# Per-block layer-2 statistics spread over the MLP steps, the second half of the next graph's first layernorm moved later, and the matching Vector and Pool reordering

A Trainium2 kernel in raw Bass, reviewed for correctness before it was run.

## The reference

~~~python
import numpy as np
import jax
import jax.numpy as jnp
def _softmax(x, axis=-1):
    return jax.nn.softmax(x, axis=axis)
def _gelu(x):
    return jax.nn.gelu(x, approximate=True)
def _silu(x):
    return jax.nn.silu(x)
def _sigmoid(x):
    return jax.nn.sigmoid(x)
def _layernorm(x, axis=-1, eps=1e-05):
    m = jnp.mean(x, axis=axis, keepdims=True)
    v = jnp.var(x, axis=axis, keepdims=True)
    return (x - m) / jnp.sqrt(v + eps)
def _scatter_add(tgt, idx, src, axis=0):
    return tgt.at[idx].add(src)
def _segment_sum(src, seg, n):
    return jax.ops.segment_sum(src, seg, n)
kernel_name = 'mk_adj_preln_d4_adj_r2_6491fc'
def setup_inputs(seed: int=0):
    np.random.seed(seed)
    _w = jnp.asarray
    def _rec_inputs():
        import jax
        import jax.numpy as jnp
        _gk = jax.random.key(seed)
        x = -8.015e-05 + 0.9999 * jax.random.normal(jax.random.fold_in(_gk, 1), (8, 1024, 128), jnp.float32)
        _w = (1.0 + jnp.arange(1024, dtype=jnp.float32)) ** (-0.5)
        _w = _w / _w.mean()
        _pij = jnp.clip(0.00195312 * _w[:, None] * _w[None, :], 0.0, 1.0)
        _a = jax.random.uniform(jax.random.fold_in(_gk, 2), (8, 1024, 1024)) < _pij
        _a = jnp.logical_or(_a, jnp.swapaxes(_a, -1, -2))
        _a = jnp.logical_or(_a, jnp.eye(1024, dtype=bool))
        _af = _a.astype(jnp.float32)
        _af = _af * jax.random.uniform(jax.random.fold_in(_gk, 3), (8, 1024, 1024), jnp.float32, 0.05, 0.999837)
        adj = _af
        return (x, adj)
    x, adj = _rec_inputs()
    def _L0_gnn_setup():
        import jax, jax.numpy as jnp
        import numpy as np
        GROUPS = [list(range(25)), [0, 1, 2, 3, 4, 5, 6, 7, 8], [0, 9, 10, 11, 12, 13, 14], [6, 7, 8, 12, 13, 14], [3, 4, 5, 9, 10, 11]]
        B, N, D_IN, D_HID = (4096, 25, 128, 256)
        def _graph_conv(x, adj, W, b):
            n = adj.shape[-1]
            A = adj + jnp.eye(n, dtype=adj.dtype)
            deg = jnp.sum(A, axis=-1)
            deg_safe = jnp.where(deg == 0, 1.0, deg)
            dinv = jnp.where(deg == 0, 0.0, deg_safe ** (-0.5))
            norm_adj = dinv[:, :, None] * A * dinv[:, None, :]
            support = jnp.einsum('bnd,de->bne', x, W)
            out = jnp.einsum('bnm,bme->bne', norm_adj, support) + b
            return jax.nn.relu(out)
        key = jax.random.key(seed)
        ks = jax.random.split(key, 7)
        s1 = float(np.sqrt(6.0 / (D_IN + D_HID)))
        s2 = float(np.sqrt(6.0 / (D_HID + D_IN)))
        return {'x': jax.random.normal(ks[0], (B, N, D_IN), dtype=jnp.float32), 'adj': jax.random.uniform(ks[1], (B, N, N), dtype=jnp.float32), 'W1': jax.random.uniform(ks[2], (5, D_IN, D_HID), jnp.float32, -s1, s1), 'b1': jnp.zeros((5, D_HID), dtype=jnp.float32), 'W2': jax.random.uniform(ks[3], (5, D_HID, D_IN), jnp.float32, -s2, s2), 'b2': jnp.zeros((5, D_IN), dtype=jnp.float32), 'fusion_w': jnp.ones((5,), dtype=jnp.float32)}
    _L0_gnn_all = _L0_gnn_setup()
    _L0_gnn_in = {k: v for k, v in _L0_gnn_all.items() if k in ('W1', 'b1', 'W2', 'b2', 'fusion_w')}
    del _L0_gnn_all
    def _L1_gnn_setup():
        import jax, jax.numpy as jnp
        import numpy as np
        B, N, D, H = (8, 1024, 128, 512)
        RMS_EPS = 1e-06
        def _rmsnorm(h, w, eps=RMS_EPS):
            var = jnp.mean(jnp.square(h), axis=-1, keepdims=True)
            return h * jax.lax.rsqrt(var + eps) * w
        key = jax.random.key(seed)
        ks = jax.random.split(key, 5)
        x = jax.random.normal(ks[0], (B, N, D), dtype=jnp.float32)
        adjacency = jax.random.uniform(ks[1], (B, N, N), dtype=jnp.float32)
        epsilon = jnp.zeros((), dtype=jnp.float32)
        W1 = jax.random.normal(ks[2], (D, H), dtype=jnp.float32) * (1.0 / np.sqrt(D))
        b1 = jnp.zeros((H,), dtype=jnp.float32)
        rms_weight = jnp.ones((H,), dtype=jnp.float32)
        W2 = jax.random.normal(ks[3], (H, D), dtype=jnp.float32) * (1.0 / np.sqrt(H))
        b2 = jnp.zeros((D,), dtype=jnp.float32)
        return {'x': x, 'adjacency': adjacency, 'epsilon': epsilon, 'W1': W1, 'b1': b1, 'rms_weight': rms_weight, 'W2': W2, 'b2': b2}
    _L1_gnn_all = _L1_gnn_setup()
    _L1_gnn_in = {k: v for k, v in _L1_gnn_all.items() if k in ('epsilon', 'W1', 'b1', 'rms_weight', 'W2', 'b2')}
    del _L1_gnn_all
    def _L2_gnn_setup():
        import jax, jax.numpy as jnp
        import numpy as np
        LN_EPS = 1e-05
        key = jax.random.key(seed)
        k1, k2, k3, k4 = jax.random.split(key, 4)
        B, N, F, O = (8, 1024, 128, 128)
        x = jax.random.normal(k1, (B, N, F), dtype=jnp.float32)
        adj = jax.random.uniform(k2, (B, N, N), dtype=jnp.float32)
        gamma = jnp.ones((F,), jnp.float32)
        beta = jnp.zeros((F,), jnp.float32)
        W_self = jax.random.normal(k3, (F, O), dtype=jnp.float32) * (1.0 / np.sqrt(F))
        W_neigh = jax.random.normal(k4, (F, O), dtype=jnp.float32) * (1.0 / np.sqrt(F))
        return {'x': x, 'adj': adj, 'gamma': gamma, 'beta': beta, 'W_self': W_self, 'W_neigh': W_neigh}
    _L2_gnn_all = _L2_gnn_setup()
    _L2_gnn_in = {k: v for k, v in _L2_gnn_all.items() if k in ('gamma', 'beta', 'W_self', 'W_neigh')}
    del _L2_gnn_all
    def _L3_gnn_setup():
        import jax, jax.numpy as jnp
        import numpy as np
        B, N, F_IN, F_OUT = (8, 1024, 128, 128)
        key = jax.random.key(seed)
        k1, k2, k3, k4 = jax.random.split(key, 4)
        node_features = jax.random.normal(k1, (B, N, F_IN), dtype=jnp.float32)
        adj_matrix = jax.random.uniform(k2, (B, N, N), dtype=jnp.float32)
        lim = 1.0 / np.sqrt(F_IN)
        W = jax.random.uniform(k3, (F_OUT, F_IN), minval=-lim, maxval=lim, dtype=jnp.float32)
        b = jax.random.uniform(k4, (F_OUT,), minval=-lim, maxval=lim, dtype=jnp.float32)
        return {'node_features': node_features, 'adj_matrix': adj_matrix, 'W': W, 'b': b}
    _L3_gnn_all = _L3_gnn_setup()
    _L3_gnn_in = {k: v for k, v in _L3_gnn_all.items() if k in ('W', 'b')}
    del _L3_gnn_all
    return {'x': x, 'adj': adj, 'L0_gnn_W1': _L0_gnn_in['W1'], 'L0_gnn_b1': _L0_gnn_in['b1'], 'L0_gnn_W2': _L0_gnn_in['W2'], 'L0_gnn_b2': _L0_gnn_in['b2'], 'L0_gnn_fusion_w': _L0_gnn_in['fusion_w'], 'L1_gnn_epsilon': _L1_gnn_in['epsilon'], 'L1_gnn_W1': _L1_gnn_in['W1'], 'L1_gnn_b1': _L1_gnn_in['b1'], 'L1_gnn_rms_weight': _L1_gnn_in['rms_weight'], 'L1_gnn_W2': _L1_gnn_in['W2'], 'L1_gnn_b2': _L1_gnn_in['b2'], 'L2_gnn_gamma': _L2_gnn_in['gamma'], 'L2_gnn_beta': _L2_gnn_in['beta'], 'L2_gnn_W_self': _L2_gnn_in['W_self'], 'L2_gnn_W_neigh': _L2_gnn_in['W_neigh'], 'L3_gnn_W': _L3_gnn_in['W'], 'L3_gnn_b': _L3_gnn_in['b']}
def reference(x, adj, L0_gnn_W1, L0_gnn_b1, L0_gnn_W2, L0_gnn_b2, L0_gnn_fusion_w, L1_gnn_epsilon, L1_gnn_W1, L1_gnn_b1, L1_gnn_rms_weight, L1_gnn_W2, L1_gnn_b2, L2_gnn_gamma, L2_gnn_beta, L2_gnn_W_self, L2_gnn_W_neigh, L3_gnn_W, L3_gnn_b):
    import jax
    import jax.numpy as jnp
    def _L0_gnn_ref(x, adj, W1, b1, W2, b2, fusion_w):
        import jax, jax.numpy as jnp
        import numpy as np
        GROUPS = [list(range(25)), [0, 1, 2, 3, 4, 5, 6, 7, 8], [0, 9, 10, 11, 12, 13, 14], [6, 7, 8, 12, 13, 14], [3, 4, 5, 9, 10, 11]]
        B, N, D_IN, D_HID = (4096, 25, 128, 256)
        def _graph_conv(x, adj, W, b):
            n = adj.shape[-1]
            A = adj + jnp.eye(n, dtype=adj.dtype)
            deg = jnp.sum(A, axis=-1)
            deg_safe = jnp.where(deg == 0, 1.0, deg)
            dinv = jnp.where(deg == 0, 0.0, deg_safe ** (-0.5))
            norm_adj = dinv[:, :, None] * A * dinv[:, None, :]
            support = jnp.einsum('bnd,de->bne', x, W)
            out = jnp.einsum('bnm,bme->bne', norm_adj, support) + b
            return jax.nn.relu(out)
        norm_w = jax.nn.softmax(fusion_w)
        fused = jnp.zeros_like(x)
        for g, idx_list in enumerate(GROUPS):
            idx = jnp.asarray(idx_list)
            x_g = x[:, idx, :]
            adj_g = adj[:, idx][:, :, idx]
            h = _graph_conv(x_g, adj_g, W1[g], b1[g])
            out_g = _graph_conv(h, adj_g, W2[g], b2[g])
            fused = fused.at[:, idx, :].add(norm_w[g] * out_g)
        return fused
    def _L1_gnn_ref(x, adjacency, epsilon, W1, b1, rms_weight, W2, b2):
        import jax, jax.numpy as jnp
        import numpy as np
        B, N, D, H = (8, 1024, 128, 512)
        RMS_EPS = 1e-06
        def _rmsnorm(h, w, eps=RMS_EPS):
            var = jnp.mean(jnp.square(h), axis=-1, keepdims=True)
            return h * jax.lax.rsqrt(var + eps) * w
        neighbor_sum = jnp.einsum('bnm,bmd->bnd', adjacency, x)
        agg = epsilon * x + neighbor_sum
        h = jnp.einsum('bnd,dh->bnh', agg, W1) + b1
        h = jax.nn.silu(_rmsnorm(h, rms_weight))
        out = jnp.einsum('bnh,hd->bnd', h, W2) + b2
        return out
    def _L2_gnn_ref(x, adj, gamma, beta, W_self, W_neigh):
        import jax, jax.numpy as jnp
        import numpy as np
        LN_EPS = 1e-05
        mu = jnp.mean(x, axis=-1, keepdims=True)
        var = jnp.mean(jnp.square(x - mu), axis=-1, keepdims=True)
        xn = (x - mu) * jax.lax.rsqrt(var + LN_EPS) * gamma + beta
        d_out = jnp.sum(adj, axis=1)
        d_in = jnp.sum(adj, axis=2)
        s_out = jnp.where(d_out != 0, jax.lax.rsqrt(d_out), 0.0)
        s_in = jnp.where(d_in != 0, jax.lax.rsqrt(d_in), 0.0)
        A_norm = s_out[:, :, None] * adj * s_in[:, None, :]
        eye = jnp.eye(adj.shape[1], dtype=adj.dtype)
        L = eye[None, :, :] - A_norm
        neighbor = jnp.einsum('bij,bjf->bif', L, xn)
        pre = xn @ W_self + neighbor @ W_neigh
        return jax.nn.softplus(pre)
    def _L3_gnn_ref(node_features, adj_matrix, W, b):
        import jax, jax.numpy as jnp
        import numpy as np
        B, N, F_IN, F_OUT = (8, 1024, 128, 128)
        degree = jnp.sum(adj_matrix, axis=-1)
        d_inv_sqrt = jnp.power(degree, -0.5)
        d_inv_sqrt = jnp.where(jnp.isinf(d_inv_sqrt), 0.0, d_inv_sqrt)
        norm_adj = adj_matrix * d_inv_sqrt[:, :, None] * d_inv_sqrt[:, None, :]
        transformed = jnp.einsum('bnf,of->bno', node_features, W) + b
        output = jnp.einsum('bnm,bmo->bno', norm_adj, transformed)
        return jax.nn.relu(output)
    h = jnp.maximum(_layernorm(x, axis=-1), 0.0)
    x = x + _L0_gnn_ref(h, adj, L0_gnn_W1, L0_gnn_b1, L0_gnn_W2, L0_gnn_b2, L0_gnn_fusion_w)
    h = jnp.maximum(_layernorm(x, axis=-1), 0.0)
    x = x + _L1_gnn_ref(h, adj, L1_gnn_epsilon, L1_gnn_W1, L1_gnn_b1, L1_gnn_rms_weight, L1_gnn_W2, L1_gnn_b2)
    h = jnp.maximum(_layernorm(x, axis=-1), 0.0)
    x = x + _L2_gnn_ref(h, adj, L2_gnn_gamma, L2_gnn_beta, L2_gnn_W_self, L2_gnn_W_neigh)
    h = jnp.maximum(_layernorm(x, axis=-1), 0.0)
    x = x + _L3_gnn_ref(h, adj, L3_gnn_W, L3_gnn_b)
    return x
_drawn_inputs = setup_inputs
def setup_inputs(seed=0):
    import zlib
    import numpy as np
    out = dict(_drawn_inputs(seed))
    spreads = {'L0_gnn_b1': (0.0, 0.8),
     'L0_gnn_b2': (0.0, 2.0),
     'L0_gnn_fusion_w': (1.0, 0.6),
     'L1_gnn_b1': (0.0, 0.1),
     'L1_gnn_rms_weight': (1.0, 0.2),
     'L1_gnn_b2': (0.0, 0.1),
     'L2_gnn_gamma': (1.0, 0.2),
     'L2_gnn_beta': (0.0, 0.1)}
    factors = {'L0_gnn_W1': 6.155, 'L0_gnn_W2': 5.1, 'L3_gnn_b': 2.673}
    for name, (base, spread) in spreads.items():
        noise = np.random.default_rng([zlib.crc32(name.encode()), seed]).standard_normal(out[name].shape)
        drawn = base * np.exp(spread * noise) if base else spread * noise
        out[name] = jnp.asarray(drawn.astype(out[name].dtype))
    for name, factor in factors.items():
        out[name] = (out[name] * factor).astype(out[name].dtype)
    return out
~~~

## The kernel before

This version passed the check below.

Parts that the change does not touch are left out, as marked.

~~~python
from contextlib import ExitStack
import numpy as np
import concourse.bass as bass
from concourse import mybir
B, N, D, HID = 8, 1024, 128, 512
P = 128
NB = N // P
HB = NB // 2
HALF = N // 2
KH = HID // P
G0, T0, S0 = 5, 2, 32
E0 = 256
N0 = 25
XS = 3
RS = 4
GROUPS = [list(range(25)), [0, 1, 2, 3, 4, 5, 6, 7, 8], [0, 9, 10, 11, 12, 13, 14], [6, 7, 8, 12, 13, 14],
          [3, 4, 5, 9, 10, 11]]
F32 = mybir.dt.float32
F32R = mybir.dt.float32r
ALU = mybir.AluOpType
ACT = mybir.ActivationFunctionType
AX = mybir.AxisListType
def cnt(graph, per_graph, c):
    return graph * per_graph + c
def need(eng, sem, value):
    if isinstance(value, int) and value <= 0:
        return
    eng.wait_ge(sem, value)
def build(nc, t_in, out):
    x_d, adjT_d = t_in["x"], t_in["adjT"]
    x0_d = nc.dram_tensor("x_layer0", (T0, P, D), F32).ap()
    with ExitStack() as ctx:
        def sb(name, shape, dt=F32, where=ctx):
            return where.enter_context(nc.sbuf_tensor(name, shape, dt))
        def sem(name):
            return ctx.enter_context(nc.semaphore(name))
        def bank(name):
            return ctx.enter_context(nc.psum_tensor(name, [P, HALF], F32))
        acc12 = [bank("acc12_0"), bank("acc12_1")]
        acc3 = [bank("acc3_0"), bank("acc3_1")]
        hid = [bank("hid_0"), bank("hid_1")]
        turn = bank("turn")
        mlp = bank("mlp")
        p1_bank = [turn, mlp]
        X = sb("X", [P, XS * N])
        raw = sb("raw", [P, RS, N])
        rowsum = sb("rowsum", [P, N])
        v1H, v1L = v3H, v3L = sb("v13H", [P, N], F32R), sb("v13L", [P, N], F32R)
        aggH, aggL = v2H, v2L = sb("v2H", [P, N], F32R), sb("v2L", [P, N], F32R)
        colT = sb("colT", [P, N])
        xn = sb("xn", [P, HALF])
        fT = sb("fT", [P, HALF])
        t = [sb("t_0", [P, HALF]), sb("t_1", [P, HALF])]
        t1 = [sb("t1_0", [P, HALF]), sb("t1_1", [P, HALF])]
        u = [sb("u_0", [P, HALF]), sb("u_1", [P, HALF])]
        sT = sb("sT", [P, HALF])
        z = u
        w1H, w1L = sb("w1H", [P, HID], F32R), sb("w1L", [P, HID], F32R)
        weights_in = sb("weights_in", [P, HID + 2 * D])
        w2 = weights_in[:, 0:HID]
        wneigh, w3 = weights_in[:, HID:HID + D], weights_in[:, HID + D:]
        wsum = sb("wsum", [P, D])
        ident = sb("ident", [P, P])
        epsH, epsL = sb("epsH", [P, P], F32R), sb("epsL", [P, P], F32R)
        rows_in = sb("rows_in", [P, HID + 4 * D + 1])
        wrms = rows_in[:, 0:HID]
        b2bc, gam, bet, b3bc = (rows_in[:, HID + k * D:HID + (k + 1) * D] for k in range(4))
        eps = rows_in[:, HID + 4 * D:]
        b1R = sb("b1R", [2, HID], F32R)
        onesR = sb("onesR", [2, P], F32R)
        ones = sb("ones", [P, 1])
        power = sb("power", [P, 16])
        stat6 = sb("stat6", [P, HB, 6])
        ln = ["ln1", "ln2a", "ln2b", "ln3"]
        def small(name, *shape):
            return {k: [sb(f"{name}_{k}_{g}", [P, *shape]) for g in range(2)] for k in ln}
        mv, negmean, veps = small("mv", HB, 2), small("negmean", HB), small("veps", HB)
        rstd, shift = small("rstd", HB), small("shift", HB)
        tick = sb("tick", [P, 2])
        warm = sb("warm", [P, 1])
        junk = sb("junk", [P, HID], mybir.dt.bfloat16)
        ss = sb("ss", [P, 2])
        rms_eps = sb("rms_eps", [P, 1])
        sse = sb("sse", [P, 2])
        rrms = sb("rrms", [P, 2])
        deg = sb("deg", [P, 16])
        dnz = sb("dnz", [P, 16])
        dz = sb("dz", [P, 16])
        dsafe = sb("dsafe", [P, 16])
        dpow = sb("dpow", [P, 16])
        sc_b = sb("sc_b", [P, 16])
        sc_p = sb("sc_p", [P, 16])
        def sb0(name, shape, dt=F32):
            return sb(name, shape, dt, early)
        with ExitStack() as early:
            in0 = sb0("in0", [P, 2 * T0 * D + G0])
            xr, adj0 = (in0[:, k * T0 * D:(k + 1) * T0 * D].rearrange("p (t d) -> p t d", d=D) for k in range(2))
            member = in0[:, 2 * T0 * D:]
            h0 = sb0("h0", [P, T0, D])
            w1 = sb0("w1", [P, HID])
            ma = sb0("ma", [P, T0, G0, P])
            gt1 = sb0("gt1", [P, T0, G0 * P])
            w0 = sb0("w0", [P, 2 * G0 * E0])
            w10 = w0[:, 0:G0 * E0].rearrange("p (g e) -> p g e", e=E0)
            w20 = w0[:, G0 * E0:].rearrange("p (g c d) -> p g c d", c=2, d=D)
        adjH = sb("adjH", [P, 2 * NB * N], F32R)
        with ExitStack() as early:
# ... lines 108 to 145 left out
        rs_mm, deg_steps, deg_pow = sem("rs_mm"), sem("deg_steps"), sem("deg_pow")
        ln_steps = {k: sem(k + "_steps") for k in ln}
        pow_done = {k: sem(k + "_pow") for k in ln}
        ln_rstd = {k: sem(k + "_rstd") for k in ln}
        relu_done = {k: sem(k + "_relu") for k in ("ln1", "ln2a")}
        h3_done = [sem("h3_done_0"), sem("h3_done_1")]
        vH = {k: sem(f"v{k}_hi") for k in (1, 2, 3)}
# ... lines 153 to 160 left out
        squared, msq, rms, weighted = sem("squared"), sem("mean_square"), sem("rms"), sem("weighted")
        silu_done, sT_copied, x1_done = sem("silu_done"), sem("sT_copied"), sem("x1_done")
        xn_steps, v2_scaled = sem("xn_steps"), sem("v2_scaled")
        xnT_mm, xnT_copied, p1_mm, p1_copied, p2_mm = (sem(s) for s in ("xnT_mm", "xnT_copied", "p1_mm", "p1_copied", "p2_mm"))
# ... lines 165 to 167 left out
        stored = [sem("stored_0"), sem("stored_1")]
        def xcols(graph, k0, k):
            return X[:, bass.ds((graph % XS) * N + k0 * D, k * D)]
        def tile_cols(graph, j, c0, c):
            return bass.ds(((graph + 1) % 2) * (NB * N) + j * N + c0, c)
        def blk(ap, k):
            return ap[:, k * D:(k + 1) * D]
# ... lines 175 to 180 left out
        def _(sp):
# ... lines 182 to 208 left out
            def load_x(c):
                sp.dma_start(by_block(xcols(c, 0, NB)),
                             x_d[bass.ds(c, 1)].rearrange("a (k p) d -> p (a k) d", p=P)).then_inc(xm_in, 16)
            def load_x0(c):
                sp.wait_ge(xm_in, cnt(c, 16, 16))
                sp.dma_start(xcols(c, 0, 1)[0:N0, :],
                             x0_d.rearrange("t (b n) d -> (t b) n d", n=S0)[bass.ds(c, 1), 0:N0, :]
                             .rearrange("a n d -> (a n) d")).then_inc(x0_in, 16)
# ... lines 217 to 226 left out
            def store(p):
                for g in range(2):
                    sp.wait_ge(x3_done, cnt(p, 2, g + 1))
                    sp.dma_start(out[bass.ds(p, 1), g * HALF:(g + 1) * HALF, :].rearrange("a (k p) d -> p (a k) d", p=P),
                                 by_block(xcols(p, g * HB, HB))).then_inc(stored[g], 16)
            load(0)
            load(1)
# ... lines 234 to 243 left out
        def _(pe):
# ... lines 245 to 291 left out
            def split_mm(dst, sH, sL, mH, mL, start, stop):
                mm(dst, sH, mH, start=start, stop=False)
                mm(dst, sH, mL, start=False, stop=False)
                return mm(dst, sL, mH, start=False, stop=stop)
            def a_tile(graph, acc, which, H, L, j, last_stop):
                first = 1 if which == 1 and isinstance(graph, int) and graph == 0 else 0
                if j == HB or j == first:
                    pe.wait_ge(vH[which], cnt(graph, 2, j // HB + 1))
                    pe.wait_ge(vL[which], cnt(graph, 2, j // HB + 1))
                for g in range(2):
                    last = split_mm(acc[g][:, :], blk(H, j), blk(L, j), adjH[:, tile_cols(graph, j, g * HALF, HALF)],
                                    adjL[:, tile_cols(graph, j, g * HALF, HALF)], j == first, last_stop and j == NB - 1)
                    if last_stop and j == NB - 1 and which == 2:
                        last.then_inc(a2_mm, 1)
# ... lines 306 to 332 left out
            def phase_q(b, p):
                for s in range(NB + 3):
# ... lines 335 to 366 left out
                    if b is not None and s >= 3:
                        k = s - 3
                        pe.wait_ge(sT_copied, cnt(b, NB, k + 1))
                        if k >= 1:
                            pe.wait_ge(x1_done, cnt(b, NB, k))
                        elif p is not None:
                            pe.wait_ge(p1_copied, cnt(p, 2, 2))
# ... lines 374 to 427 left out
            def xn_self(b, g):
# ... lines 429 to 431 left out
                else:
                    pe.wait_ge(x1_done, cnt(b, NB, NB))
                for k in range(HB):
                    last = mm(blk(p1_bank[g], k), blk(fT, k), wsum[:, :], start=True, stop=True)
# ... lines 436 to 467 left out
        def _(act):
# ... lines 469 to 483 left out
            def layer0():
# ... lines 485 to 495 left out
                for s in range(G0 + 2):
# ... lines 497 to 508 left out
                    if s < 2:
                        relu("ln1", 0, s)
                        v_hi(1, v1H, 0, s, relu_done["ln1"], s + 1)
                    if 2 <= s < 2 + NB - RS:
                        split_hi(0, RS + s - 2)
            def first_block():
                act.wait_ge(first_rstd, 1)
                a(blk(t1[0], 0), xcols(0, 0, 1), ACT.Relu, scale=rstd["ln1"][0][:, 0:1],
                  bias=shift["ln1"][0][:, 0:1]).then_inc(first_relu, 1)
                act.wait_ge(first_relu, 1)
                a(v1H[:, 0:D], blk(t1[0], 0), ACT.Copy).then_inc(first_hi, 1)
            def relu(kind, graph, g):
                act.wait_ge(ln_rstd[kind], cnt(graph, 2, g + 1))
                dst = t1[g] if kind == "ln1" else t[g]
                for k in range(HB):
                    last = a(blk(dst, k), xcols(graph, g * HB + k, 1), ACT.Relu, scale=rstd[kind][g][:, k:k + 1],
                             bias=shift[kind][g][:, k:k + 1])
                last.then_inc(relu_done[kind], 1)
            def v_hi(which, H, graph, g, ready, value):
                act.wait_ge(ready, value)
                a(H[:, g * HALF:(g + 1) * HALF], (t1 if which == 1 else t)[g][:, :], ACT.Copy).then_inc(vH[which], 1)
            def phase_p(b, p):
# ... lines 531 to 551 left out
                if p is not None:
                    act.wait_ge(ln_steps["ln3"], cnt(p, 6, 3))
                    for k in range(HB):
                        last = a(blk(t[0], k), xcols(p, k, 1), ACT.Relu, bias=negmean["ln3"][0][:, k:k + 1])
                    last.then_inc(h3_done[0], 1)
            def agg_hi_part(b, g):
                act.wait_ge(a1_mm, cnt(b, 2, g + 1))
                a(aggH[:, g * HALF:(g + 1) * HALF], acc12[g][:, :], ACT.Copy).then_inc(agg_hi, 1)
            def phase_q(b, p, c):
                for s in range(NB + 2):
# ... lines 562 to 584 left out
                    if b is not None and s == NB:
                        relu("ln2a", b, 0)
            def turn3_copy(p, g):
                act.wait_ge(hT_mm, cnt(p, 2, g + 1))
# ... lines 589 to 593 left out
            def phase_r(b, p, c):
# ... lines 595 to 601 left out
                if b is not None:
                    relu("ln2a", b, 1)
                if p is not None:
                    act.wait_ge(a3_tile, cnt(p, NB, NB if b is not None else 1))
# ... lines 606 to 613 left out
                if c is not None:
                    for j in range(4, NB - 2):
                        split_hi(c, j)
                    for g in range(2):
                        relu("ln1", c, g)
                    for g in range(2):
                        v_hi(1, v1H, c, g, relu_done["ln1"], cnt(c, 2, g + 1))
                if b is not None:
                    act.wait_ge(xnT_mm, cnt(b, 2, 2))
# ... lines 623 to 644 left out
        def _(dve):
            v = nc.vector
            def setup():
                v.memset(ones[:, :], 1.0)
                v.memset(rms_eps[:, :], 1e-6)
                v.memset(power[:, :], -0.5).then_inc(const_ready, 1)
            def layer0():
                dve.wait_ge(l0_in, 16 * 3)
                i2 = ident[:, :].unsqueeze(1).broadcast_to([P, T0, P])
                v.tensor_tensor(adj0, adj0, i2, ALU.add).then_inc(s0_dve, 1)
                for tt in range(T0):
                    last = v.bn_stats(st0[:, tt, :], xr[:, tt, :])
                last.then_inc(s0_dve, 1)
                v.tensor_reduce(fmx[:, 0:1], fus[:, :], AX.X, ALU.max).then_inc(s0_dve, 1)
                dve.wait_ge(s0_dve, 3)
                for tt in range(T0):
                    v.bn_aggr(mv0[:, tt, :], st0[:, tt, :])
                v.tensor_scalar(fmx[:, 1:2], fmx[:, 0:1], -1.0, None, ALU.mult).then_inc(s0_dve, 1)
                dve.wait_ge(s0_dve, 4)
# ... lines 664 to 691 left out
                for g in range(2):
                    stats("ln1", 0, g, xsrc(0, g))
                split_lo(0, 0)
                dve.wait_ge(l0_b, 16)
# ... lines 696 to 726 left out
            def first_block():
                v.tensor_copy(xcols(0, 0, 1)[0:N0, :], xr[0:N0, 0, :]).then_inc(x0_in, 16)
                dve.wait_ge(x0_in, 16)
                v.bn_stats(stat6[:, 0, :], xcols(0, 0, 1)).then_inc(first_steps, 1)
                dve.wait_ge(first_steps, 1)
                v.bn_aggr(mv["ln1"][0][:, 0, :], stat6[:, 0, :]).then_inc(first_steps, 1)
                dve.wait_ge(first_steps, 2)
                v.tensor_scalar(negmean["ln1"][0][:, 0:1], mv["ln1"][0][:, 0, 0:1], -1.0, None, ALU.mult)
                v.tensor_scalar(veps["ln1"][0][:, 0:1], mv["ln1"][0][:, 0, 1:2], 1e-5, None, ALU.add
                                ).then_inc(first_steps, 1)
                split_lo(0, NB - 1)
                weights(4)
                weights(5)
                dve.wait_ge(first_hi, 1)
                v.tensor_tensor(v1L[:, 0:D], blk(t1[0], 0), v1H[:, 0:D].bitcast(F32), ALU.subtract).then_inc(first_lo, 1)
            def weights(step):
                if step == 2:
                    dve.wait_ge(w_in, 16 * 5)
                    v.tensor_tensor(wsum[:, :], wself[:, :], wneigh, ALU.add)
                    v.tensor_copy(w1H[:, :], w1[:, :])
                    v.tensor_scalar(epsI[:, :], ident[:, :], eps[:, 0:1], None, ALU.mult)
                    v.tensor_copy(b1hi[:, :], b1r2[:, :])
                    v.tensor_copy(onesR[:, :], ones[0:2, :].broadcast_to([2, P])).then_inc(const_ready, 1)
                    return
                dve.wait_ge(const_ready, step - 1)
                if step == 3:
                    v.tensor_copy(epsH[:, :], epsI[:, :])
                    v.tensor_tensor(w1L[:, :], w1[:, :], w1H[:, :].bitcast(F32), ALU.subtract).then_inc(const_ready, 1)
                elif step == 4:
                    v.tensor_tensor(b1lo[:, :], b1r2[:, :], b1hi[:, :].bitcast(F32), ALU.subtract)
                    v.tensor_tensor(epsL[:, :], epsI[:, :], epsH[:, :].bitcast(F32), ALU.subtract).then_inc(const_ready, 1)
                elif step == 5:
                    v.tensor_scalar(b1lo[:, :], b1lo[:, :], ident[0:2, 1:2], None, ALU.mult).then_inc(const_ready, 1)
                elif step == 6:
                    v.scalar_tensor_tensor(b1R[:, :], b1hi[:, :].bitcast(F32), ident[0:2, 0:1], b1lo[:, :],
                                           ALU.mult, ALU.add).then_inc(const_ready, 1)
            def split_lo(c, j):
                dve.wait_ge(hi_ready, cnt(c, NB, j + 1))
                if j < RS and j % 2:
                    dve.wait_ge(summed, cnt(c, 2 * (NB - 1), 2 * j))
                cols = tile_cols(c, j, 0, N)
                v.tensor_tensor(adjL[:, cols], raw[:, j % RS, :], adjH[:, cols].bitcast(F32), ALU.subtract
                                ).then_inc(lo_ready, 1)
            def stats(kind, graph, g, source):
                steps = ln_steps[kind]
                v.tensor_copy(tick[:, 0:1], power[:, 0:1])
                for k in range(HB):
                    last = v.bn_stats(stat6[:, k, :], source(k))
                last.then_inc(steps, 1)
                dve.wait_ge(steps, cnt(graph, 6, 3 * g + 1))
                v.tensor_copy(tick[:, 1:2], power[:, 0:1])
                for k in range(HB):
                    last = v.bn_aggr(mv[kind][g][:, k, :], stat6[:, k, :])
                last.then_inc(steps, 1)
                dve.wait_ge(steps, cnt(graph, 6, 3 * g + 2))
                v.tensor_scalar(negmean[kind][g][:, :], mv[kind][g][:, :, 0], -1.0, None, ALU.mult)
                v.tensor_scalar(veps[kind][g][:, :], mv[kind][g][:, :, 1], 1e-5, None, ALU.add).then_inc(steps, 1)
            def v_lo(which, H, L, graph, g):
                dve.wait_ge(vH[which], cnt(graph, 2, g + 1))
                cols = slice(g * HALF, (g + 1) * HALF)
                v.tensor_tensor(L[:, cols], (t1 if which == 1 else t)[g][:, :], H[:, cols].bitcast(F32), ALU.subtract).then_inc(vL[which], 1)
            def xsrc(graph, g):
                return lambda k: xcols(graph, g * HB + k, 1)
            def tsrc(g):
                return lambda k: blk(t[g], k)
            def degrees(b):
                dve.wait_ge(deg_steps, cnt(b, 4, 1))
                dve.wait_ge(hi_ready, cnt(b, NB, NB))
                v.tensor_scalar(dz[:, :], deg[:, :], 0.0, None, ALU.is_equal)
                v.tensor_scalar(dnz[:, 0:NB], deg[:, 0:NB], 0.0, None, ALU.not_equal)
                v.tensor_scalar(dnz[:, NB:], deg[:, NB:], 0.0, -1.0, ALU.not_equal, ALU.mult).then_inc(deg_steps, 1)
                dve.wait_ge(deg_steps, cnt(b, 4, 2))
                v.tensor_tensor(dsafe[:, :], deg[:, :], dz[:, :], ALU.add).then_inc(deg_steps, 1)
            def agg_lo_part(b, g):
                dve.wait_ge(agg_hi, cnt(b, 2, g + 1))
                cols = slice(g * HALF, (g + 1) * HALF)
                v.tensor_tensor(aggL[:, cols], acc12[g][:, :], aggH[:, cols].bitcast(F32), ALU.subtract).then_inc(agg_lo, 1)
            def degrees_end(b):
                dve.wait_ge(deg_pow, cnt(b, 1, 1))
                v.tensor_tensor(sc_b[:, :], dpow[:, :], dnz[:, :], ALU.mult).then_inc(deg_steps, 1)
            def phase_p(b, p, c):
                if p is not None:
                    v.tensor_copy(sc_p[:, :], sc_b[:, :]).then_inc(sc_kept, 1)
                    dve.wait_ge(sc_kept, cnt(p, 1, 1))
                    for g in range(2):
                        dve.wait_ge(p1_copied, cnt(p, 2, g + 1))
                        dve.wait_ge(p2_mm, cnt(p, 2, g + 1))
                        for k in range(HB):
                            n = g * HB + k
                            last = v.scalar_tensor_tensor(blk(z[g], k), blk(hid[g], k), sc_p[:, NB + n:NB + n + 1],
                                                          blk(z[g], k), ALU.mult, ALU.add)
                        last.then_inc(z_done, 1)
                    for g in range(2):
                        dve.wait_ge(z_done, cnt(p, 2, g + 1))
                        v.scalar_tensor_tensor(xcols(p, g * HB, HB), z[g][:, :], 0.0, xcols(p, g * HB, HB),
                                               ALU.max, ALU.add).then_inc(xz_done, 1)
                    if b is not None:
                        for j in range(NB - 2, NB):
                            split_lo(b, j)
                if c is not None:
                    for g in range(2):
                        stats_1(c, g)
                if p is not None:
                    for g in range(2):
                        if b is not None and g == 1:
                            agg_lo_part(b, 0)
                        dve.wait_ge(xz_done, cnt(p, 2, g + 1))
                        dve.wait_ge(sp_steps, cnt(p, 6, 5 + g))
                        v.tensor_tensor(xcols(p, g * HB, HB), xcols(p, g * HB, HB), t[g][:, :], ALU.add
                                        ).then_inc(x2_done, 1)
                        dve.wait_ge(x2_done, cnt(p, 2, g + 1))
                        stats("ln3", p, g, xsrc(p, g))
                elif b is not None:
                    agg_lo_part(b, 0)
            def phase_q(b, p, c):
                for s in range(NB + 3):
                    if b is not None and s == 2:
                        dve.wait_ge(rs_mm, cnt(b, 2, 2))
                        v.tensor_copy(deg[:, 0:NB], acc3[1][:, 0:NB]).then_inc(deg_steps, 1)
                    if b is not None and s < NB:
                        dve.wait_ge(w1_mm, cnt(b, NB, s + 1))
                        if s >= 2:
                            dve.wait_ge(turn_mm, cnt(b, NB, s - 1))
                        dve.wait_ge(squared, cnt(b, NB, s + 1))
                        v.tensor_tensor(u[s % 2][:, :], hid[s % 2][:, :], wrms[:, :], ALU.mult).then_inc(weighted, 1)
                        if s == 1:
                            agg_lo_part(b, 1)
                    if b is not None and s == 2:
                        degrees(b)
                    if b is not None and s >= 3:
                        k = s - 3
                        dve.wait_ge(w2_mm, cnt(b, NB, k + 1))
                        if k == 0:
                            dve.wait_ge(xb2, cnt(b, 1, 1))
                        v.tensor_tensor(xcols(b, k, 1), xcols(b, k, 1), mlp[:, 0:D], ALU.add).then_inc(x1_done, 1)
                    if p is not None and s == 2:
                        for k in range(HB):
                            last = v.tensor_scalar(blk(t[1], k), xcols(p, HB + k, 1), mv["ln3"][1][:, k, 0:1], 0.0,
                                                   ALU.subtract, ALU.max)
                        last.then_inc(h3_done[1], 1)
                    if p is not None and s in (3, 5):
                        g = s // 2 - 1
                        dve.wait_ge(pow_done["ln3"], cnt(p, 2, g + 1))
                        dve.wait_ge(t3_mm, cnt(p, 2, g + 1))
                        for k in range(HB):
                            bank3 = acc3[1] if b is not None else mlp
                            last = v.scalar_tensor_tensor(blk(t[g], k), blk(bank3, k), rstd["ln3"][g][:, k:k + 1],
                                                          b3bc, ALU.mult, ALU.add)
                        last.then_inc(v3_steps, 1)
                        dve.wait_ge(v3_steps, cnt(p, 4, 2 * g + 1))
                        for k in range(HB):
                            n = g * HB + k
                            last = v.tensor_scalar(blk(t[g], k), blk(t[g], k), sc_p[:, n:n + 1], None, ALU.mult)
                        last.then_inc(v3_steps, 1)
                    if p is not None and s in (4, 6):
                        g = s // 2 - 2
                        dve.wait_ge(v3_steps, cnt(p, 4, 2 * g + 2))
                        v.tensor_copy(v3H[:, g * HALF:(g + 1) * HALF], t[g][:, :]).then_inc(vH[3], 1)
                        v_lo(3, v3H, v3L, p, s // 2 - 2)
                    if b is not None and s == HB + 3:
                        dve.wait_ge(x1_done, cnt(b, NB, HB))
                        stats("ln2a", b, 0, xsrc(b, 0))
                    if b is not None and s == NB + 1:
                        xn_norm(b, 0)
            def xn_norm(b, g):
                dve.wait_ge(relu_done["ln2a"], cnt(b, 2, g + 1))
                stats("ln2b", b, g, tsrc(g))
                for k in range(HB):
                    last = v.scalar_tensor_tensor(blk(t[g], k), blk(t[g], k), mv["ln2b"][g][:, k, 0:1], gam[:, :],
                                                  ALU.subtract, ALU.mult)
                last.then_inc(xn_steps, 1)
            def xn_end(b, g):
                dve.wait_ge(pow_done["ln2b"], cnt(b, 2, g + 1))
                dve.wait_ge(xn_steps, cnt(b, 4, 2 * g + 1))
                if g == 1:
                    dve.wait_ge(xnT_mm, cnt(b, 2, 1))
                    dve.wait_ge(v2_scaled, cnt(b, 2, 1))
                for k in range(HB):
                    last = v.scalar_tensor_tensor(blk(xn, k), blk(t[g], k), rstd["ln2b"][g][:, k:k + 1], bet[:, :],
                                                  ALU.mult, ALU.add)
                last.then_inc(xn_steps, 1)
            def xn_scale(b, g):
                dve.wait_ge(xn_steps, cnt(b, 4, 2 * g + 2))
                for k in range(HB):
                    n = g * HB + k
                    last = v.tensor_scalar(blk(t[g], k), blk(xn, k), sc_b[:, n:n + 1], None, ALU.mult)
                last.then_inc(v2_scaled, 1)
            def output(b, p, g):
                dve.wait_ge(oT_mm, cnt(p, 2, g + 1))
                if b is not None:
                    dve.wait_ge(turn_mm, cnt(b, NB, NB))
                s_in = sc_p[:, g * HB:(g + 1) * HB].unsqueeze(2).broadcast_to([P, HB, D])
                v.scalar_tensor_tensor(by_block(z[g][:, :]), by_block(acc3[g][:, :]), 0.0, s_in,
                                       ALU.max, ALU.mult).then_inc(o_scaled, 1)
                dve.wait_ge(o_scaled, cnt(p, 2, g + 1))
                v.tensor_tensor(xcols(p, g * HB, HB), xcols(p, g * HB, HB), z[g][:, :], ALU.add
                                ).then_inc(x3_done, 1)
            def phase_r(b, p, c):
                if b is not None:
                    degrees_end(b)
                    xn_end(b, 0)
                    xn_scale(b, 0)
                    dve.wait_ge(x1_done, cnt(b, NB, NB))
                    stats("ln2a", b, 1, xsrc(b, 1))
                if b is not None:
                    v_lo(2, v2H, v2L, b, 0)
                if c is not None:
                    split_lo(c, 0)
                    split_lo(c, 1)
                if b is not None:
                    xn_norm(b, 1)
                if b is None:
                    output(b, p, 0)
                if p is not None:
                    dve.wait_ge(a3_tile, cnt(p, NB, NB if b is not None else 2))
                    v.tensor_copy(colT[:, HALF:], acc3[1][:, :]).then_inc(o_copied2, 1)
                if b is not None:
                    xn_end(b, 1)
                    xn_scale(b, 1)
                if b is not None:
                    v_lo(2, v2H, v2L, b, 1)
                if c is not None:
                    split_lo(c, 2)
                    split_lo(c, 3)
                if p is not None and b is not None:
                    output(b, p, 0)
                if c is not None:
                    split_lo(c, 4)
                if p is not None:
                    output(b, p, 1)
                if c is not None:
                    split_lo(c, 5)
                    v_lo(1, v1H, v1L, c, 0)
                if b is not None:
                    dve.wait_ge(a2_mm, cnt(b, 2, 2))
                    if p is not None:
                        dve.wait_ge(oT_mm, cnt(p, 2, 2))
                    v.tensor_copy(colT[:, HALF:], acc12[1][:, :]).then_inc(nb_copied2, 1)
                if c is not None:
                    v_lo(1, v1H, v1L, c, 1)
            def stats_1(c, g):
                if g == 0:
                    dve.wait_ge(x0_in, cnt(c, 16, 16))
                stats("ln1", c, g, xsrc(c, g))
            setup()
            layer0()
            first_block()
            weights(6)
            phase_p(0, None, 1)
            phase_q(0, None, 1)
# ... lines 977 to 988 left out
        def _(pool):
            gp = nc.gpsimd
            def pw(dst, src, n):
                return gp.tensor_tensor(dst, src, power[:, 0:n], ALU.pow)
            def add_rows(c, j):
                for h in range(2):
                    add_half(c, j, h)
            def add_half(c, j, h):
                cols = slice(h * HALF, (h + 1) * HALF)
                if h == 0:
                    pool.wait_ge(raw_in[j % RS], cnt(c, 16 * (NB // RS), 16 * (j // RS + 1)))
                if j == 1:
                    if h == 0:
                        pool.wait_ge(raw_in[0], cnt(c, 16 * (NB // RS), 16))
                        if not isinstance(c, int) or c >= 1:
                            pool.wait_ge(rs_mm, cnt(c - 1, 2, 2))
                    first = raw[:, 0, cols]
                else:
                    pool.wait_ge(summed, cnt(c, 2 * (NB - 1), 2 * (j - 2) + h + 1))
                    first = rowsum[:, cols]
                gp.tensor_tensor(rowsum[:, cols], first, raw[:, j % RS, cols], ALU.add).then_inc(summed, 1)
            def rstd_of(kind, graph, g):
                pool.wait_ge(ln_steps[kind], cnt(graph, 6, 3 * g + 3))
                pw(rstd[kind][g][:, :], veps[kind][g][:, :], HB).then_inc(pow_done[kind], 1)
                if kind in ("ln2b", "ln3"):
                    return
                pool.wait_ge(pow_done[kind], cnt(graph, 2, g + 1))
                gp.tensor_tensor(shift[kind][g][:, :], negmean[kind][g][:, :], rstd[kind][g][:, :], ALU.mult
                                 ).then_inc(ln_rstd[kind], 1)
            def phase_p(b, p, c):
                if b is not None and p is not None:
                    for j in range(NB - 2, NB):
                        add_rows(b, j)
                if c is not None:
                    rstd_of("ln1", c, 0)
                    rstd_of("ln1", c, 1)
                if p is not None:
                    rstd_of("ln3", p, 0)
                    if b is None:
                        rstd_of("ln3", p, 1)
            def phase_q(b, p, c):
                for s in range(NB):
                    if b is not None:
                        pool.wait_ge(squared, cnt(b, NB, s + 1))
                        if s >= 2:
                            pool.wait_ge(silu_done, cnt(b, NB, s - 1))
                        e = s % 2
                        gp.tensor_tensor(sse[:, e:e + 1], ss[:, e:e + 1], rms_eps[:, :], ALU.add).then_inc(msq, 1)
                        pool.wait_ge(msq, cnt(b, NB, s + 1))
                        pw(rrms[:, e:e + 1], sse[:, e:e + 1], 1).then_inc(rms, 1)
                    if b is not None and p is not None and s == 0:
                        rstd_of("ln3", p, 1)
                    if c is not None and 2 <= s:
                        add_half(c, s // 2, s % 2)
                if b is not None:
                    rstd_of("ln2a", b, 0)
                    pool.wait_ge(deg_steps, cnt(b, 4, 3))
                    pw(dpow[:, :], dsafe[:, :], 2 * NB).then_inc(deg_pow, 1)
            def phase_r(b, p, c):
                if b is not None:
                    rstd_of("ln2b", b, 0)
                    rstd_of("ln2a", b, 1)
                    rstd_of("ln2b", b, 1)
                if c is not None:
                    for j in range(RS, NB - 2):
                        add_rows(c, j)
                    plus_b2(c)
            def plus_b2(c):
                pool.wait_ge(relu_done["ln1"], cnt(c, 2, 2))
                gp.tensor_tensor(by_block(xcols(c, 0, NB)), by_block(xcols(c, 0, NB)), over_blocks(b2bc, NB), ALU.add
                                 ).then_inc(xb2, 1)
            pool.wait_ge(const_ready, 1)
            pool.wait_ge(s0_dve, 5)
            pw(rs0[:, :], ve0[:, :], T0).then_inc(s0_pool, 1)
            pool.wait_ge(s0_dve, 6)
            pw(dg0[:, 3, :], dg0[:, 2, :], T0 * G0).then_inc(s0_pool, 1)
            add_rows(0, 1)
            rstd_of("ln1", 0, 0)
            rstd_of("ln1", 0, 1)
            for j in range(2, NB):
                add_rows(0, j)
            pool.wait_ge(first_steps, 3)
            pw(rstd["ln1"][0][:, 0:1], veps["ln1"][0][:, 0:1], 1).then_inc(first_pow, 1)
            pool.wait_ge(first_pow, 1)
            gp.tensor_tensor(shift["ln1"][0][:, 0:1], negmean["ln1"][0][:, 0:1], rstd["ln1"][0][:, 0:1], ALU.mult
                             ).then_inc(first_rstd, 1)
            pool.wait_ge(first_relu, 1)
            pool.wait_ge(w_in, 16 * 5)
            plus_b2(0)
            phase_p(0, None, 1)
            phase_q(0, None, 1)
            phase_r(0, None, 1)
            with pool.Fori(1, B - 1) as i:
                phase_p(i, i - 1, i + 1)
                phase_q(i, i - 1, i + 1)
# ... lines 1084 to 1088 left out
def kernel(**inputs):
# ... lines 1090 to 1120 left out
    t_in = {k[3:]: nc.dram_tensor(k, a.shape, F32, kind="ExternalInput").ap() for k, a in arrays.items()}
    out = nc.dram_tensor("out", x.shape, F32, kind="ExternalOutput").ap()
# ... lines 1123 to 1125 left out
~~~

## The change

The change shortens the Vector engine's critical stretches. The layer-2 layernorm statistics are taken one 128-column block at a time as each residual block is finished, into their own buffer `stat6_x1`, and are aggregated once per half. The second half of the next graph's first layernorm moves out of the crowded first phase to step NB of the MLP phase, and Pool takes its power later to match. The copy of `acc3[1]` into `colT` now comes before `xn_norm(b, 1)`, so the tensor engine gets its operand sooner.

~~~diff
--- before.py
+++ after.py
@@ -70,8 +70,9 @@
         onesR = sb("onesR", [2, P], F32R)
         ones = sb("ones", [P, 1])
         power = sb("power", [P, 16])
         stat6 = sb("stat6", [P, HB, 6])
+        stat6_x1 = sb("stat6_x1", [P, HB, 6])
         ln = ["ln1", "ln2a", "ln2b", "ln3"]
         def small(name, *shape):
             return {k: [sb(f"{name}_{k}_{g}", [P, *shape]) for g in range(2)] for k in ln}
         mv, negmean, veps = small("mv", HB, 2), small("negmean", HB), small("veps", HB)
@@ -767,17 +768,19 @@
                 cols = tile_cols(c, j, 0, N)
                 v.tensor_tensor(adjL[:, cols], raw[:, j % RS, :], adjH[:, cols].bitcast(F32), ALU.subtract
                                 ).then_inc(lo_ready, 1)
             def stats(kind, graph, g, source):
-                steps = ln_steps[kind]
                 v.tensor_copy(tick[:, 0:1], power[:, 0:1])
                 for k in range(HB):
                     last = v.bn_stats(stat6[:, k, :], source(k))
-                last.then_inc(steps, 1)
+                last.then_inc(ln_steps[kind], 1)
+                stats_end(kind, graph, g, stat6)
+            def stats_end(kind, graph, g, parts):
+                steps = ln_steps[kind]
                 dve.wait_ge(steps, cnt(graph, 6, 3 * g + 1))
                 v.tensor_copy(tick[:, 1:2], power[:, 0:1])
                 for k in range(HB):
-                    last = v.bn_aggr(mv[kind][g][:, k, :], stat6[:, k, :])
+                    last = v.bn_aggr(mv[kind][g][:, k, :], parts[:, k, :])
                 last.then_inc(steps, 1)
                 dve.wait_ge(steps, cnt(graph, 6, 3 * g + 2))
                 v.tensor_scalar(negmean[kind][g][:, :], mv[kind][g][:, :, 0], -1.0, None, ALU.mult)
                 v.tensor_scalar(veps[kind][g][:, :], mv[kind][g][:, :, 1], 1e-5, None, ALU.add).then_inc(steps, 1)
@@ -823,10 +826,9 @@
                     if b is not None:
                         for j in range(NB - 2, NB):
                             split_lo(b, j)
                 if c is not None:
-                    for g in range(2):
-                        stats_1(c, g)
+                    stats_1(c, 0)
                 if p is not None:
                     for g in range(2):
                         if b is not None and g == 1:
                             agg_lo_part(b, 0)
@@ -882,13 +884,21 @@
                         g = s // 2 - 2
                         dve.wait_ge(v3_steps, cnt(p, 4, 2 * g + 2))
                         v.tensor_copy(v3H[:, g * HALF:(g + 1) * HALF], t[g][:, :]).then_inc(vH[3], 1)
                         v_lo(3, v3H, v3L, p, s // 2 - 2)
-                    if b is not None and s == HB + 3:
-                        dve.wait_ge(x1_done, cnt(b, NB, HB))
-                        stats("ln2a", b, 0, xsrc(b, 0))
+                    if b is not None and s >= HB:
+                        x1_stats(b, s - HB)
+                    if c is not None and s == NB:
+                        stats_1(c, 1)
                     if b is not None and s == NB + 1:
                         xn_norm(b, 0)
+            def x1_stats(b, k):
+                dve.wait_ge(x1_done, cnt(b, NB, k + 1))
+                v.tensor_copy(tick[:, 0:1], power[:, 0:1])
+                last = v.bn_stats(stat6_x1[:, k % HB, :], xcols(b, k, 1))
+                if k % HB == HB - 1:
+                    last.then_inc(ln_steps["ln2a"], 1)
+                    stats_end("ln2a", b, k // HB, stat6_x1)
             def xn_norm(b, g):
                 dve.wait_ge(relu_done["ln2a"], cnt(b, 2, g + 1))
                 stats("ln2b", b, g, tsrc(g))
                 for k in range(HB):
@@ -925,22 +935,21 @@
                 if b is not None:
                     degrees_end(b)
                     xn_end(b, 0)
                     xn_scale(b, 0)
-                    dve.wait_ge(x1_done, cnt(b, NB, NB))
-                    stats("ln2a", b, 1, xsrc(b, 1))
+                    x1_stats(b, NB - 1)
                 if b is not None:
                     v_lo(2, v2H, v2L, b, 0)
                 if c is not None:
                     split_lo(c, 0)
                     split_lo(c, 1)
-                if b is not None:
-                    xn_norm(b, 1)
                 if b is None:
                     output(b, p, 0)
                 if p is not None:
                     dve.wait_ge(a3_tile, cnt(p, NB, NB if b is not None else 2))
                     v.tensor_copy(colT[:, HALF:], acc3[1][:, :]).then_inc(o_copied2, 1)
+                if b is not None:
+                    xn_norm(b, 1)
                 if b is not None:
                     xn_end(b, 1)
                     xn_scale(b, 1)
                 if b is not None:
@@ -1020,9 +1029,8 @@
                     for j in range(NB - 2, NB):
                         add_rows(b, j)
                 if c is not None:
                     rstd_of("ln1", c, 0)
-                    rstd_of("ln1", c, 1)
                 if p is not None:
                     rstd_of("ln3", p, 0)
                     if b is None:
                         rstd_of("ln3", p, 1)
@@ -1046,8 +1054,11 @@
                     pw(dpow[:, :], dsafe[:, :], 2 * NB).then_inc(deg_pow, 1)
             def phase_r(b, p, c):
                 if b is not None:
                     rstd_of("ln2b", b, 0)
+                if c is not None:
+                    rstd_of("ln1", c, 1)
+                if b is not None:
                     rstd_of("ln2a", b, 1)
                     rstd_of("ln2b", b, 1)
                 if c is not None:
                     for j in range(RS, NB - 2):
~~~

## The check

The check is the build for the chip, then a run in the instruction-level simulator with its race detector on. The run must end, and the outputs must be finite and agree with the reference within bounds. The ways it can end:

A. it passes
B. a data race: two accesses to the same memory (SBUF, PSUM or DRAM) that nothing orders, a PSUM bank conflict among them
C. a semaphore race: a wait that different increments can meet, or an increment or clear that is not ordered with a wait and can change what the wait sees
D. deadlock or hang: instructions wait on each other for ever, whether the build finds the cycle, the simulator stops, or the run times out
E. NaN or inf turns up in an output or on the way
F. wrong values: finite, but they differ from the reference by more than the check allows
G. a read of memory that was never written or still holds another tile's data, or an access out of bounds
H. the build refuses the kernel: no space, an operand or instruction that the hardware rules do not allow, or a check of the builder such as low-precision accumulation
I. the chip stops the program with an error

## The review, before the run

**Counts on `ln_steps["ln2a"]`.** `x1_stats` runs in `phase_q` under `s >= HB`, so s = 4..10 gives k = 0..6, and `phase_r` adds k = 7. Increments come only at k = 3 and k = 7, each followed by the two in `stats_end`. That is six per graph, matching `cnt(graph, 6, 3 * g + 1)` and `+ 2`, and Pool's `3 * g + 3`. Vector is the only incrementer.

**`stat6_x1` reuse.** Blocks 0..3 are written at s = 4..7. `bn_aggr` reads them at s = 7 behind a wait on the last `bn_stats`, and in-order completion covers the earlier three. Block 4 reuses slot 0 at s = 8, after `stats_end` has waited for `bn_aggr` (`3 * g + 2`). Every slot is written before it is read. The separate buffer is needed, because `stats_1(c, 1)` at s = 8 and `xn_norm(b, 0)` at s = 9 use `stat6` while partial layer-2 results are live.

**X blocks.** At step s the residual add finishes block s-3, while `x1_stats` reads block s-4 behind `x1_done >= cnt(b, NB, k + 1)`. The increment it needs was issued one step earlier on the same queue, so it cannot block.

**`ln1`, second half.**
- `stats_1(c, 1)` has no `x0_in` wait of its own. Vector already made that wait in `stats_1(c, 0)` in `phase_p`, and `load_x0` follows `xm_in`.
- `plus_b2(c)` rewrites X only after `relu_done["ln1"]`, which depends on these statistics.
- The old `veps` and `negmean` were read by Pool for graph b. That read leads to ACT's `relu`, then `vH[1]`, then Vector's `v_lo(1, …, 1)`, all before the new write.
- Pool's overwrite of `rstd["ln1"][1]` and `shift["ln1"][1]` follows the earlier `plus_b2` wait on both relus.
- ACT consumes `ln_rstd["ln1"]` only in `layer0` and `phase_r` in the code shown, so the later Pool power is not late for any visible waiter.

**Deadlock.**
- Pool's new `phase_r` order is ln2b(b,0), ln1(c,1), ln2a(b,1), ln2b(b,1). Vector produces these at s = 9, at s = 8, early in `phase_r`, and after the `colT` copy. No cycle results.
- `xn_norm(b, 1)` now follows the wait on `a3_tile`. What it yields is `ln_steps["ln2b"]` and `xn_steps`, which reach the tensor engine only through `xn_end(b, 1)`.
- `xn_end(b, 1)` already stood behind that same wait, so the tensor engine cannot have needed it to finish layer 3.
- Pool's `add_rows(c, 4)` and `add_rows(c, 5)` are delayed. They feed graph c's row sums, not p's a3 tiles.
- `relu("ln2a", b, 1)` stands before ACT's own `a3_tile` wait for the whole a3 product.

**`colT`.** The earlier copy still follows the whole a3 product. The previous readers of `colT` were closed by `p2_mm` in `phase_p`.

**Least trusted place.** `x1_stats` writes `tick[:, 0:1]` at every step. Take graph 0, with no p work. The copy at s = 5 follows the wait `x1_done >= 2`, which was raised before the copy at s = 4. No semaphore therefore covers that pair of writes.

Nothing reads `tick`. Both writes are on one in-order queue, with a `bn_stats` and two larger operations between them. The Trainium skill's VectorE page documents stale same-engine read-after-write, which this is not. ACT's single `junk` buffer looks like the same write-after-write pattern in the passing version, although those lines are left out. A detector that objects to same-engine write pairs would flag this place.

**Space.** The new tensor takes 96 bytes per partition. The visible persistent tensors come to about 90 KB. Adding `adjH` and an equal-sized `adjL` gives about 221 KB, against 224 KiB active on the SBUF page. The old version already built at nearly that size, so the addition is probably harmless.

**Numerics.** The same blocks, `bn_stats` and `bn_aggr` are used, so values do not change.

Chances: A 81%, B 9%, C 1%, D 4%, E 0.5%, F 1%, G 0.5%, H 2.5%, I 0.5%.

Forecast: A

## The result

The version failed with a data race.

~~~text
RaceCondition: Single-core race (core 0)
WRITE(tick) without proper synchronization with prior op WRITE(tick) which is DVE instruction #125, but this WRITE is only synchronized with DVE instructions through #124.
Prior Instruction I-2532 : DVE TensorCopy wait:S[x1_done]>=1 out=[dt.float32@tick_set:[[2, 128], [1, 1]]] in=[dt.float32@power_set:[[16, 128], [1, 1]]] 
Current Instruction I-2541 : DVE TensorCopy wait:S[x1_done]>=2 out=[dt.float32@tick_set:[[2, 128], [1, 1]]] in=[dt.float32@power_set:[[16, 128], [1, 1]]] 
~~~

## The repair

A later version passed the same check. Against the failing version:

~~~diff
--- before.py
+++ after.py
@@ -71,19 +71,19 @@
         ones = sb("ones", [P, 1])
         power = sb("power", [P, 16])
         stat6 = sb("stat6", [P, HB, 6])
         stat6_x1 = sb("stat6_x1", [P, HB, 6])
         ln = ["ln1", "ln2a", "ln2b", "ln3"]
         def small(name, *shape):
             return {k: [sb(f"{name}_{k}_{g}", [P, *shape]) for g in range(2)] for k in ln}
         mv, negmean, veps = small("mv", HB, 2), small("negmean", HB), small("veps", HB)
         rstd, shift = small("rstd", HB), small("shift", HB)
-        tick = sb("tick", [P, 2])
+        tick = sb("tick", [P, 2 + NB])
         warm = sb("warm", [P, 1])
         junk = sb("junk", [P, HID], mybir.dt.bfloat16)
         ss = sb("ss", [P, 2])
         rms_eps = sb("rms_eps", [P, 1])
         sse = sb("sse", [P, 2])
         rrms = sb("rrms", [P, 2])
         deg = sb("deg", [P, 16])
         dnz = sb("dnz", [P, 16])
         dz = sb("dz", [P, 16])
@@ -887,19 +887,19 @@
                         v_lo(3, v3H, v3L, p, s // 2 - 2)
                     if b is not None and s >= HB:
                         x1_stats(b, s - HB)
                     if c is not None and s == NB:
                         stats_1(c, 1)
                     if b is not None and s == NB + 1:
                         xn_norm(b, 0)
             def x1_stats(b, k):
                 dve.wait_ge(x1_done, cnt(b, NB, k + 1))
-                v.tensor_copy(tick[:, 0:1], power[:, 0:1])
+                v.tensor_copy(tick[:, 2 + k:3 + k], power[:, 0:1])
                 last = v.bn_stats(stat6_x1[:, k % HB, :], xcols(b, k, 1))
                 if k % HB == HB - 1:
                     last.then_inc(ln_steps["ln2a"], 1)
                     stats_end("ln2a", b, k // HB, stat6_x1)
             def xn_norm(b, g):
                 dve.wait_ge(relu_done["ln2a"], cnt(b, 2, g + 1))
                 stats("ln2b", b, g, tsrc(g))
                 for k in range(HB):
                     last = v.scalar_tensor_tensor(blk(t[g], k), blk(t[g], k), mv["ln2b"][g][:, k, 0:1], gam[:, :],
~~~

## Which parts matter

Each of these was run through the same check:

- only the part of the repair at lines 80 to 80 (from `tick = sb("tick", [P, 2])`) of the failing version: failed with a data race, as before
- only the part of the repair at lines 896 to 896 (from `v.tensor_copy(tick[:, 0:1], power[:, 0:1])`) of the failing version: was refused by the build ("IndexError: slice (Some(2), Some(3), None) for dimension 1 is out of range [0, 2] for [128, 2] /   line 645, in build: @block.vector /   line 985, in _: phase_q(0, None, 1)")

## Why

**The fault.** `x1_stats` writes one `tick` column for every block with `v.tensor_copy(tick[:, 0:1], power[:, 0:1])`. It raises a semaphore only at `if k % HB == HB - 1:`, that is at k = 3 and k = 7. After the copies of the other blocks, nothing that `x1_stats` itself issues tells Vector that the copy has finished before the column is next written.

The earlier `stats` wrote the same column, but each call raised `ln_steps` on its last `bn_stats` and then waited for that value. Every `tick` write was therefore covered before the next one. Splitting the function per block took that cover away from most of the writes.

**How the message arises.** The two waits in the message, `S[x1_done]>=1` and `S[x1_done]>=2`, belong to k = 0 and k = 1 of graph 0. `x1_stats(b, s - HB)` puts them at s = 4 and s = 5. With `p` None, Vector's order is:

1. At s = 4: the multiply into `u[0]`, then the residual add of block 1, which raises `x1_done` to 2.
2. Still at s = 4: the k = 0 copy into `tick[:, 0:1]`, then `bn_stats` without an increment.
3. At s = 5: the multiply into `u[1]`, then the residual add of block 2, which raises `x1_done` to 3.
4. Still at s = 5: the k = 1 copy, waiting only for `x1_done` of 2.

The value 2 came from the add directly before the first copy. That fits the numbers in the message: the add would be #124 and the copy is #125. The wait on #124 says nothing about #125. The other waits of step 5 are on other engines' progress. In the printed lines they reach back only to Vector increments made earlier than the copy. Program order on Vector's queue does not by itself count as synchronisation for the detector.

By the same count, in graph 0 with `p` None, the pairs k = 1 to 2 and k = 2 to 3 are also uncovered. So are k = 4 against the `tick` write of `stats_1(c, 1)` at s = 8, and k = 5 against the one inside `xn_norm(b, 0)` at s = 9. The pair k = 3 to 4 is covered by `stats_end`, and k = 6 to 7 by the `xn_steps` wait in `xn_scale`. The run stopped at the first pair, so these further cases are read from the code (not run).

**The repair.** Writing `tick[:, 2 + k:3 + k]` gives each of the eight blocks its own column, apart from columns 0 and 1 that `stats` and `stats_end` use. The two writes no longer touch the same bytes, so no order between them is needed. A column comes round again only in the next graph, and the full check passed with that reuse.

Widening to `tick = sb("tick", [P, 2 + NB])` only makes room. Alone it failed with the same race, because every copy still went to column 0. The column change alone was refused by the build with an `IndexError`, because slice 2 to 3 lies outside `[128, 2]`. Both lines are needed, and the second is the one that removes the overlap. The repair cures the reported race by taking the sharing away; it adds no wait.

**Not settled.** Whether waiting for one more residual add at k = 1..3 would have covered the three pairs from k = 0 to k = 3 was not run. The two remaining cases would need something else in any event. What `tick` serves for is not shown: no printed line reads it.

## On a chip

On the printed code the race does no harm to values: both copies store the same constant from `power`, set once to -0.5, and no printed line reads `tick`, so either order leaves the same bytes. The Trainium skill's page on the VectorE perf modes documents stale same-engine reads after writes, which this pair is not. No chip run is shown, so harmlessness rests on the code alone.

## The review in hindsight

The review found the exact pair, the exact steps and the reason: "No semaphore therefore covers that pair of writes." It then forecast A and left 9% for B. The step that went wrong is: "Nothing reads `tick`. Both writes are on one in-order queue". That argues that the data is safe, while the check asks whether a semaphore orders the accesses.

It did say that a detector which objects to same-engine write pairs would flag the place, but it leaned towards one that lets them pass, with the words "ACT's single `junk` buffer looks like the same write-after-write pattern in the passing version". The uses of `junk` are in omitted lines, so whether some chain of waits orders them was not checkable. The precedent could not carry that weight.

The printed code held a better precedent. In the old `stats`, every `tick` write was followed by an increment and by Vector's own wait, as in `dve.wait_ge(steps, cnt(graph, 6, 3 * g + 1))`, before the column was written again. That shows the printed lines of the passing version held no uncovered `tick` pair, and that the change removed the cover. The review also named only one kind of collision; it did not count the write by `stats_1(c, 1)`, which has only one `bn_stats` between it and the k = 4 copy.

## What to carry to other kernels

When a routine with one semaphore step per call is split into smaller pieces, list every scratch buffer it writes, including those nobody reads, and find for each consecutive pair of writes the wait or the explicit drain that proves the first one finished. This race detector does not take the Vector engine's program order by itself as that proof. A wait on an increment issued just before the earlier write does not cover it: here one instruction, #124 against #125, made the difference. Giving each piece its own column, in a buffer widened to hold them, removes the overlap between the pieces of one round; any reader of the buffer, and the reuse of a column in the next round, still have to be checked.
